# A change to a kernel

A Trainium2 kernel in Tile for eight cores. Each change is traced through the code before it is run; then its result is given, and at the end why.

## The inputs

From the reference program:

~~~python
kernel_name = 'mk_adj_resnorm_d1_adj_r2_dffa20'
_drawn_inputs = setup_float32
def setup_float32(seed: int=0):
    np.random.seed(seed)
    _w = jnp.asarray
    def _rec_inputs():
        import jax
        import jax.numpy as jnp
        _gk = jax.random.key(0)
        x = -0.0002928 + 1 * jax.random.normal(jax.random.fold_in(_gk, 1), (8192, 128), jnp.float32)
        _w = (1.0 + jnp.arange(8192, dtype=jnp.float32)) ** (-0.5)
        _w = _w / _w.mean()
        _pij = jnp.clip(0.000976562 * _w[:, None] * _w[None, :], 0.0, 1.0)
        _a = jax.random.uniform(jax.random.fold_in(_gk, 2), (8192, 8192)) < _pij
        _a = jnp.logical_or(_a, jnp.eye(8192, dtype=bool))
        _af = _a.astype(jnp.float32)
        _af = _af * jax.random.uniform(jax.random.fold_in(_gk, 3), (8192, 8192), jnp.float32, 0.05, 6.10351e-05)
        adj = _af
        return (x, adj)
    x, adj = _rec_inputs()
    def _L0_gnn_setup():
        import jax, jax.numpy as jnp
        import numpy as np
        N_NODES = 8192
        D_FEAT = 128
        key = jax.random.key(0)
        k1, k2, k3, k4 = jax.random.split(key, 4)
        X = jax.random.normal(k1, (N_NODES, D_FEAT), dtype=jnp.float32)
        A_hat = jax.random.uniform(k2, (N_NODES, N_NODES), dtype=jnp.float32) / N_NODES
        w = jax.random.uniform(k3, (N_NODES,), dtype=jnp.float32)
        W_agg = jax.random.normal(k4, (D_FEAT, D_FEAT), dtype=jnp.float32) / np.sqrt(D_FEAT)
        return {'X': X, 'A_hat': A_hat, 'w': w, 'W_agg': W_agg}
    _L0_gnn_all = _L0_gnn_setup()
    _L0_gnn_in = {k: v for k, v in _L0_gnn_all.items() if k in ('w', 'W_agg')}
    del _L0_gnn_all
    return {'x': x, 'adj': adj, 'L0_gnn_w': _L0_gnn_in['w'], 'L0_gnn_W_agg': _L0_gnn_in['W_agg']}
def setup_float32(seed=0):
    import zlib
    import numpy as np
    out = dict(_drawn_inputs(seed))
    spreads = {}
    factors = {}
    for name, (base, spread) in spreads.items():
        noise = np.random.default_rng([zlib.crc32(name.encode()), seed]).standard_normal(out[name].shape)
        drawn = base * np.exp(spread * noise) if base else spread * noise
        out[name] = jnp.asarray(drawn.astype(out[name].dtype))
    for name, factor in factors.items():
        out[name] = (out[name] * factor).astype(out[name].dtype)
    return out
def setup_inputs():
    return {k: jnp.asarray(v).astype(jnp.bfloat16) for k, v in setup_float32(0).items()}
~~~

## The kernel

This version passes the check below.

~~~python
import concourse.bass as bass
import concourse.tile as tile
from concourse import mybir
from concourse.libnrt import (
    PhysicalAddress,
    get_dma_mask_from_physical,
    logical_to_physical_core_id,
)
FP32 = mybir.dt.float32
BF16 = mybir.dt.bfloat16
ALU = mybir.AluOpType
ACTF = mybir.ActivationFunctionType
ENG = mybir.EngineType
N_CORES = 8
N = 8192
D = 128
HALF = N // 2
PAIR_ROWS = 2048
EPS = 1e-5
class Chunk:
    def __init__(self, name, off, n):
        self.name, self.off, self.n = name, off, n
        self.own, self.p = n // 2, n // 4
class Direct:
    def __init__(self, name, off, n):
        self.name, self.off, self.n, self.k = name, off, n, n // 32
SHARED = [Chunk("a0", 0, 512), Chunk("a1", 512, 512), Chunk("a2", 1024, 512), Chunk("b", 1536, 384)]
DIRECT = [Direct("d0", 1920, 96), Direct("d1", 2016, 32)]
D_OFF = DIRECT[0].off
D_ROWS = PAIR_ROWS - D_OFF
def input_shard_spec():
    return {"adj": (("core_a", "core_b"), "hbm")}
def route(arm, rank):
    lead = arm.logical - arm.logical % N_CORES
    target = logical_to_physical_core_id(lead + rank, arm.node_id_4, trn_type="TRN2")
    mask = get_dma_mask_from_physical(arm.pa.phys, target)
    return PhysicalAddress.from_phys(target), mask
def arrivals(arm, ranks):
    lead = arm.logical - arm.logical % N_CORES
    total = 0
    for r in ranks:
        src = logical_to_physical_core_id(lead + r, arm.node_id_4, trn_type="TRN2")
        total += get_dma_mask_from_physical(src, arm.pa.phys).bit_count()
    return total
def kernel(tc: tile.TileContext, ins: dict, outs: list) -> None:
    nc = tc.nc
    with (
        tc.sbuf_pool(name="const", bufs=1) as cpool,
        tc.sbuf_pool(name="araw", bufs=20) as apool,
        tc.sbuf_pool(name="work", bufs=3) as work,
        tc.sbuf_pool(name="tp", bufs=3) as tpool,
        tc.psum_pool(name="pagg", bufs=3) as pagg,
        tc.psum_pool(name="pout", bufs=2) as pout,
        tc.psum_pool(name="psig", bufs=1) as psig,
    ):
        part = {
            c.name: cpool.tile([128, c.own], BF16, name=f"part_{c.name}") for c in SHARED
        }
        recv = {
            c.name: cpool.tile([c.p, N_CORES, 2, D], BF16, name=f"recv_{c.name}") for c in SHARED
        }
        for d in DIRECT:
            recv[d.name] = cpool.tile([128, 2, 4, d.n], BF16, name=f"recv_{d.name}")
            nc.vector.memset(recv[d.name][:], 0.0)
        shared = [t[:] for t in part.values()] + [t[:] for t in recv.values()]
        with (
            tc.collective(
                replica_groups=[list(range(N_CORES))],
                shared_outs=shared,
                sems=2 * len(SHARED) + len(DIRECT),
            ) as cc,
            tc.manual_schedule(
                engines={ENG.DVE, ENG.PE, ENG.Activation, ENG.SP, ENG.Pool}
            ),
        ):
            Body(tc, cc, ins, outs[0], part, recv, cpool, apool, work, tpool, pagg, pout, psig).run()
class Body:
    def __init__(self, tc, cc, ins, out, part, recv, cpool, apool, work, tpool, pagg, pout, psig):
        self.tc, self.nc, self.cc = tc, tc.nc, cc
        self.ins, self.out, self.part, self.recv = ins, out, part, recv
        self.cpool, self.apool, self.work, self.tpool = cpool, apool, work, tpool
        self.pagg, self.pout, self.psig = pagg, pout, psig
        names = [c.name for c in SHARED]
        self.xsem = {n: cc.sems[i] for i, n in enumerate(names)}
        gathered = names + [d.name for d in DIRECT]
        self.gsem = {n: cc.sems[len(names) + i] for i, n in enumerate(gathered)}
        self.hooks = []
        self.y, self.mv, self.rs = {}, {}, {}
    def setup(self):
        nc, cpool = self.nc, self.cpool
        x, w, wagg = self.ins["x"], self.ins["L0_gnn_w"], self.ins["L0_gnn_W_agg"]
        pid = nc.partition_id()
        h = pid & 1
        pair = nc.s_assert_within(pid >> 1, 0, 3)
        self.h, self.is0 = h, pid == 0
        self.x_sb = [cpool.tile([128, 16, D], BF16, name=f"x_sb{m}") for m in range(2)]
        x_half = x[bass.ds(h * HALF, HALF), :].rearrange("(q m r u) f -> m q r (u f)", q=4, m=2, r=32)
        for m in range(2):
            nc.scalar.dma_start(self.x_sb[m][:], x_half[m])
        x2row = x[:, :].rearrange("(q k) f -> q (k f)", k=2)
        w2row = w[:].rearrange("(q k) -> q k", k=2)
        base = pair * (PAIR_ROWS // 2) + h
        na = SHARED[0].p * 3
        w_row = cpool.tile([1, D_ROWS], BF16, name="w_row")
        nc.gpsimd.dma_start(
            w_row[:], w[bass.ds(pair * PAIR_ROWS + D_OFF, D_ROWS)].unsqueeze(0)
        )
        b = SHARED[3]
        wo_a = cpool.tile([128, 3, 2], BF16, name="wo_a")
        wo_b = cpool.tile([b.p, 1, 2], BF16, name="wo_b")
        wo_d = {d.name: cpool.tile([128, d.k], BF16, name=f"wo_{d.name}") for d in DIRECT}
        xo_a = cpool.tile([128, 3, 2 * D], BF16, name="xo_a")
        xo_b = cpool.tile([b.p, 1, 2 * D], BF16, name="xo_b")
        xo_d = {d.name: cpool.tile([128, d.k, D], BF16, name=f"xo_{d.name}") for d in DIRECT}
        w_sb = self.w_sb = cpool.tile([D, D], BF16, name="w_sb")
        with nc.allow_non_contiguous_dma(reason="per-row scalars"):
            nc.gpsimd.dma_start(
                wo_a[:], w2row[bass.ds(base, na, step=2)].rearrange("(s p) k -> p s k", s=3)
            )
            nc.gpsimd.dma_start(wo_b[:, 0], w2row[bass.ds(base + b.off // 2, b.p, step=2)])
            for d in DIRECT:
                nc.gpsimd.dma_start(
                    wo_d[d.name][:],
                    bass.AP(tensor=w, offset=d.off, ap=[[PAIR_ROWS, 4], [d.k, 32], [1, d.k]]),
                )
        nc.gpsimd.dma_start(w_sb[:], wagg[:, :])
        nc.gpsimd.dma_start(
            xo_a[:], x2row[bass.ds(base, na, step=2)].rearrange("(s p) c -> p s c", s=3)
        )
        nc.gpsimd.dma_start(xo_b[:, 0], x2row[bass.ds(base + b.off // 2, b.p, step=2)])
        for d in DIRECT:
            nc.gpsimd.dma_start(
                xo_d[d.name][:],
                bass.AP(
                    tensor=x, offset=d.off * D, ap=[[PAIR_ROWS * D, 4], [d.k * D, 32], [1, d.k * D]]
                ),
            )
        eps_sb = self.eps_sb = cpool.tile([128, 1], FP32, name="eps_sb")
        nc.gpsimd.memset(eps_sb[:], EPS)
        ones = cpool.tile([1, 128], BF16, name="ones")
        nc.gpsimd.memset(ones[:], 1.0)
        sg_a = cpool.tile([128, 3, 2], FP32, name="sg_a")
        sg_b = cpool.tile([b.p, 1, 2], FP32, name="sg_b")
        nc.scalar.activation(sg_a[:], wo_a[:], ACTF.Sigmoid)
        nc.scalar.activation(sg_b[:], wo_b[:], ACTF.Sigmoid)
        sn_a = cpool.tile([128, 3, 2], FP32, name="sn_a")
        sn_b = cpool.tile([b.p, 1, 2], FP32, name="sn_b")
        nc.scalar.activation(sn_a[:], wo_a[:], ACTF.Sigmoid, scale=-1.0)
        nc.scalar.activation(sn_b[:], wo_b[:], ACTF.Sigmoid, scale=-1.0)
        sn_d = {d.name: cpool.tile([128, d.k], FP32, name=f"sn_{d.name}") for d in DIRECT}
        for d in DIRECT:
            nc.scalar.activation(sn_d[d.name][:], wo_d[d.name][:], ACTF.Sigmoid, scale=-1.0)
        pw = self.psig.tile([128, D_ROWS], FP32, name="pw")
        nc.tensor.matmul(pw[:], lhsT=ones[:], rhs=w_row[:], start=True, stop=True)
        self.s_bc = cpool.tile([128, D_ROWS], FP32, name="s_bc")
        nc.scalar.activation(self.s_bc[:], pw[:], ACTF.Sigmoid)
        warm = cpool.tile([128, 1], FP32, name="warm")
        nc.scalar.activation(warm[:], eps_sb[:], ACTF.Sqrt)
        self.sg, self.x2 = {}, {}
        for i, c in enumerate(SHARED):
            if c is b:
                xo, sn, self.sg[c.name] = xo_b[:, 0], sn_b[:, 0], sg_b[:, 0]
            else:
                xo, sn, self.sg[c.name] = xo_a[:, i], sn_a[:, i], sg_a[:, i]
            self.keep(c.name, c.p, 2, xo.rearrange("p (k f) -> p k f", k=2), sn)
        for d in DIRECT:
            self.keep(d.name, 128, d.k, xo_d[d.name][:], sn_d[d.name][:])
        self.yo = {c.name: self.cpool.tile([c.p, 2, D], BF16, name=f"yo_{c.name}") for c in SHARED}
        for d in DIRECT:
            self.yo[d.name] = self.cpool.tile([128, d.k, D], BF16, name=f"yo_{d.name}")
    def keep(self, name, p, k, xo, sn):
        nc = self.nc
        nc.gpsimd.tensor_scalar(sn, sn, 1.0, None, ALU.add)
        x2 = self.cpool.tile([p, k, D], FP32, name=f"x2_{name}")
        for j in range(k):
            nc.gpsimd.tensor_scalar(x2[:, j], xo[:, j], sn[:, j : j + 1], None, ALU.mult)
        self.x2[name] = x2
    def swap(self, c, agp):
        for arm in self.tc.SwitchCoreId([ENG.Pool], n=512):
            rank = arm.logical % N_CORES
            pa, mask = route(arm, rank ^ 1)
            self.cc.remote_dma(
                self.part[c.name][:], agp[:, 1 - rank % 2],
                remote_sem=self.xsem[c.name],
                pid=pa.pnc, routing_id=pa.rid, dma_engine_mask=mask,
            )
            self.cc.wait_inc(
                self.xsem[c.name], arrivals(arm, [rank ^ 1]), acquire=[self.part[c.name][:]]
            )
    def gather(self, name, src, slot):
        dst = self.recv[name]
        for arm in self.tc.SwitchCoreId([ENG.Pool], n=512):
            rank = arm.logical % N_CORES
            pa, mask = route(arm, 0)
            self.cc.remote_dma(
                slot(dst, rank), src,
                remote_sem=self.gsem[name],
                pid=pa.pnc, routing_id=pa.rid, dma_engine_mask=mask,
            )
            if rank == 0:
                self.cc.wait_inc(
                    self.gsem[name], arrivals(arm, range(N_CORES)), acquire=[dst[:]]
                )
    def load(self, src, cols):
        raw = self.apool.tile([128, cols], BF16, name="raw", tag=f"raw{cols}",
                              bufs=20 if cols == 1024 else 2)
        self.nc.sync.dma_start(raw[:], src)
        return raw
    def transpose(self, dst, raw, ms):
        pairs = raw[:].bitcast(FP32).rearrange("p (m r b) -> p m b r", m=ms, r=32)
        flat = dst.rearrange("p t c e -> p (t c e)").bitcast(FP32)
        self.nc.vector.transpose(flat.rearrange("p (m b c) -> p m b c", m=ms, b=8), pairs)
    def unit(self, off, n, pieces=1):
        nc, g = self.nc, n // 32
        adj = self.ins["adj"]
        nt, cols = 32 // pieces, 1024 // pieces
        ps = self.pagg.tile([128, 128], FP32, name="ps")
        for m in range(pieces):
            t_sb = self.tpool.tile([128, g, nt // 2, 32, 2], BF16, name="t_sb",
                                   tag=f"t{g}_{pieces}", bufs=3 if g == 4 else pieces)
            for i in range(g):
                src = adj[off + 32 * i : off + 32 * i + 32, :].rearrange("c (q m) -> q c m", q=4)
                raw = self.load(src[:, :, m * cols : (m + 1) * cols], cols)
                self.transpose(t_sb[:, i], raw, 2 // pieces)
                self.groups += 1.0 / pieces
                self.run_hooks()
            for tt in range(nt):
                t = m * nt + tt
                nc.tensor.matmul(
                    ps[:, :n], lhsT=self.x_sb[t // 16][:, t % 16],
                    rhs=t_sb[:, :, tt // 2, :, tt % 2],
                    start=(t == 0), stop=(t == 31),
                )
        return ps
    def run_hooks(self):
        while self.hooks and self.hooks[0][0] <= self.groups:
            self.hooks.pop(0)[1]()
    def at(self, lag, fn):
        self.hooks.append((self.groups + lag, fn))
        self.hooks.sort(key=lambda e: e[0])
    def project(self, c, agp):
        nc, p = self.nc, c.p
        po = self.pout.tile([128, 2, D], FP32, name="po")
        for k in range(2):
            mine = agp[:, bass.ds(self.h, 1), :].rearrange("f o (p k) -> f (o k) p", k=2)[:, k]
            nc.tensor.matmul(po[:p, k], lhsT=mine, rhs=self.w_sb[:], start=True, stop=False)
            other = self.part[c.name][:].rearrange("f (p k) -> f k p", k=2)[:, k]
            nc.tensor.matmul(po[:p, k], lhsT=other, rhs=self.w_sb[:], start=False, stop=True)
        z = self.work.tile([128, 2, D], FP32, name="z")
        for k in range(2):
            nc.scalar.activation(
                z[:p, k], po[:p, k], ACTF.Relu, scale=self.sg[c.name][:, k : k + 1]
            )
        self.y[c.name] = z
    def stats(self, name, p, k):
        nc = self.nc
        y = self.y[name]
        st = self.work.tile([128, 3, 6], FP32, name="st")
        mv = self.work.tile([128, 3, 2], FP32, name="mv")
        rs = self.work.tile([128, 3], FP32, name="rs")
        for j in range(k):
            nc.vector.bn_stats(st[:p, j], y[:p, j])
        for j in range(k):
            nc.vector.bn_aggr(mv[:p, j], st[:p, j])
        nc.scalar.activation(rs[:p, :k], mv[:p, :k, 1], ACTF.Sqrt, bias=self.eps_sb[:p])
        self.mv[name], self.rs[name] = mv, rs
    def shared_stats(self, c):
        z = self.y[c.name]
        self.nc.vector.tensor_tensor(z[: c.p], z[: c.p], self.x2[c.name][:], ALU.add)
        self.stats(c.name, c.p, 2)
    def normalise(self, name, p, k):
        nc = self.nc
        mv, rs, y = self.mv[name], self.rs[name], self.y[name]
        nb = self.work.tile([128, 3], FP32, name="nb")
        nc.vector.reciprocal(rs[:p, :k], rs[:p, :k])
        nc.vector.scalar_tensor_tensor(
            nb[:p, :k], mv[:p, :k, 0], -1.0, rs[:p, :k], ALU.mult, ALU.mult
        )
        for j in range(k):
            nc.scalar.activation(
                self.yo[name][:, j], y[:p, j], ACTF.Identity,
                bias=nb[:p, j : j + 1], scale=rs[:p, j : j + 1],
            )
    def shared_finish(self, c):
        self.normalise(c.name, c.p, 2)
        self.gather(c.name, self.yo[c.name][:], lambda dst, r: dst[:, r])
    def shared_chunk(self, c, lags):
        agp = self.work.tile([128, 2, c.own], BF16, name="agp", tag=f"agp{c.n}", bufs=2)
        for s in range(c.n // 128):
            ps = self.unit(c.off + 128 * s, 128)
            self.nc.scalar.copy(
                agp[:, :, 64 * s : 64 * s + 64].rearrange("f h (p k) -> f p h k", k=2),
                ps[:].rearrange("f (p h k) -> f p h k", h=2, k=2),
            )
        self.swap(c, agp)
        self.last_agp = agp
        for lag, fn in zip(
            lags,
            (lambda: self.project(c, agp), lambda: self.shared_stats(c), lambda: self.shared_finish(c)),
        ):
            self.at(lag, fn)
    def direct_evac(self, d, ps):
        ag = self.work.tile([128, d.n], BF16, name=f"ag_{d.name}", bufs=1)
        o = d.off - D_OFF
        self.nc.vector.tensor_tensor(
            ag[:], ps[:, : d.n], self.s_bc[:, o : o + d.n], ALU.mult
        )
        self.gather(d.name, ag[:], lambda dst, r: dst[:, r % 2, r // 2])
    def direct_project(self, d):
        nc = self.nc
        po = self.pout.tile([128, d.k, D], FP32, name=f"po_{d.name}", bufs=1)
        for b in range(d.k):
            for hh in range(2):
                lhsT = self.recv[d.name][:, hh].rearrange("f q (i k) -> f k (q i)", k=d.k)[:, b]
                nc.tensor.matmul(
                    po[:, b], lhsT=lhsT, rhs=self.w_sb[:],
                    start=(hh == 0), stop=(hh == 1),
                )
        self.po_d = getattr(self, "po_d", {})
        self.po_d[d.name] = po
    def direct_stats(self, d):
        y = self.work.tile([128, d.k, D], FP32, name=f"y_{d.name}", bufs=1)
        self.nc.vector.scalar_tensor_tensor(
            y[:], self.po_d[d.name][:], 0.0, self.x2[d.name][:], ALU.max, ALU.add
        )
        self.y[d.name] = y
        self.stats(d.name, 128, d.k)
    def direct_last(self, d):
        nc = self.nc
        mv, rs, y = self.mv[d.name], self.rs[d.name], self.y[d.name]
        nc.vector.reciprocal(rs[:, : d.k], rs[:, : d.k])
        for j in range(d.k):
            nc.vector.tensor_scalar(
                self.yo[d.name][:, j], y[:, j], mv[:, j, 0:1], rs[:, j : j + 1],
                ALU.subtract, ALU.mult,
            )
    def store_shared(self, c):
        dst = bass.AP(
            tensor=self.out, offset=c.off * D,
            ap=[[4 * D, c.p], [PAIR_ROWS * D, 4], [1, 4 * D]],
        )
        src = self.recv[c.name][:].rearrange("p (q h) k f -> p q (h k f)", h=2)
        self.nc.sync.dma_start(dst, src, cond=self.is0)
    def store_direct(self, d):
        dst = bass.AP(
            tensor=self.out, offset=d.off * D,
            ap=[[PAIR_ROWS * D, 4], [d.k * D, 32], [1, d.k * D]],
        )
        self.nc.sync.dma_start(
            dst, self.yo[d.name][:].rearrange("p k f -> p (k f)"), cond=self.is0
        )
    def run(self):
        self.groups = 0.0
        self.setup()
        a0, a1, a2, b = SHARED
        d0, d1 = DIRECT
        for c in (a0, a1):
            self.shared_chunk(c, (8, 10, 11))
        self.shared_chunk(a2, (8, 10, 11))
        self.shared_chunk(b, (99, 99, 99))
        self.hooks = []
        agp_b = self.last_agp
        ps0 = self.unit(d0.off, d0.n)
        ps1 = self.unit(d1.off, d1.n, 2)
        self.direct_evac(d0, ps0)
        self.direct_evac(d1, ps1)
        self.project(b, agp_b)
        self.shared_stats(b)
        self.direct_project(d0)
        self.direct_project(d1)
        self.shared_finish(b)
        self.direct_stats(d0)
        self.normalise(d0.name, 128, d0.k)
        self.direct_stats(d1)
        self.direct_last(d1)
        for c in SHARED:
            self.store_shared(c)
        self.store_direct(d0)
        self.store_direct(d1)
~~~

## The check

Each version is built for the chip and then run in the instruction-level simulator with its race detector on. The run must end, and the outputs must be finite and agree with the reference within bounds. A version can fail by a data race, a semaphore race, a deadlock, NaN or inf, wrong values, a read of memory that it has not written, or a refusal by the build. The simulator fills memory that was never written with NaN and refuses most reads of bytes that still belong to an earlier tile. Tile gives a tile its slot at its first write; tiles of one tag take their slots in the order in which the code first writes them, while other ready work may be reordered; a deadlock over slots is found when the kernel is built. The race detector takes semaphore waits and drains, with what follows from them, as order. Queue order serves between TensorE's matmuls and transposes, except in the row-tile case below; on another engine it does not order a compute instruction's write after an earlier compute instruction's read, whatever the distance. It also counts as data races, when nothing orders them, two engines on one PSUM bank and 32-partition quadrant, reads included; two matmuls from different row tiles of one tiling mode into one bank and quadrant; and two Pool instructions in which different Q7 cores both read or both write the same 16 partitions, the cores being counted from each operand's start partition. A wait on an engine's compute instruction covers its earlier compute instructions. Most reads of SBUF or PSUM bytes last written under another tensor's name are refused, padding included.

## Change 1, to the kernel above

~~~diff
--- before.py
+++ after.py
@@ -203,24 +203,28 @@
                 )
     def load(self, src, cols):
         raw = self.apool.tile([128, cols], BF16, name="raw", tag=f"raw{cols}",
-                              bufs=20 if cols == 1024 else 2)
+                              bufs=7 if cols == 1024 else 2)
         self.nc.sync.dma_start(raw[:], src)
         return raw
+    def group_src(self, row):
+        return self.ins["adj"][row : row + 32, :].rearrange("c (q m) -> q c m", q=4)
     def transpose(self, dst, raw, ms):
         pairs = raw[:].bitcast(FP32).rearrange("p (m r b) -> p m b r", m=ms, r=32)
         flat = dst.rearrange("p t c e -> p (t c e)").bitcast(FP32)
         self.nc.vector.transpose(flat.rearrange("p (m b c) -> p m b c", m=ms, b=8), pairs)
     def unit(self, off, n, pieces=1):
         nc, g = self.nc, n // 32
-        adj = self.ins["adj"]
         nt, cols = 32 // pieces, 1024 // pieces
         ps = self.pagg.tile([128, 128], FP32, name="ps")
         for m in range(pieces):
             t_sb = self.tpool.tile([128, g, nt // 2, 32, 2], BF16, name="t_sb",
                                    tag=f"t{g}_{pieces}", bufs=3 if g == 4 else pieces)
             for i in range(g):
-                src = adj[off + 32 * i : off + 32 * i + 32, :].rearrange("c (q m) -> q c m", q=4)
-                raw = self.load(src[:, :, m * cols : (m + 1) * cols], cols)
+                if self.early:
+                    raw = self.early.pop(0)
+                else:
+                    src = self.group_src(off + 32 * i)
+                    raw = self.load(src[:, :, m * cols : (m + 1) * cols], cols)
                 self.transpose(t_sb[:, i], raw, 2 // pieces)
                 self.groups += 1.0 / pieces
                 self.run_hooks()
@@ -334,13 +338,13 @@
                 self.yo[d.name][:, j], y[:, j], mv[:, j, 0:1], rs[:, j : j + 1],
                 ALU.subtract, ALU.mult,
             )
-    def store_shared(self, c):
+    def store_shared(self, c, queue):
         dst = bass.AP(
             tensor=self.out, offset=c.off * D,
             ap=[[4 * D, c.p], [PAIR_ROWS * D, 4], [1, 4 * D]],
         )
         src = self.recv[c.name][:].rearrange("p (q h) k f -> p q (h k f)", h=2)
-        self.nc.sync.dma_start(dst, src, cond=self.is0)
+        queue.dma_start(dst, src, cond=self.is0)
     def store_direct(self, d):
         dst = bass.AP(
             tensor=self.out, offset=d.off * D,
@@ -351,14 +355,14 @@
         )
     def run(self):
         self.groups = 0.0
+        self.early = [self.load(self.group_src(32 * i), 1024) for i in range(4)]
         self.setup()
         a0, a1, a2, b = SHARED
         d0, d1 = DIRECT
         for c in (a0, a1):
-            self.shared_chunk(c, (8, 10, 11))
-        self.shared_chunk(a2, (8, 10, 11))
-        self.shared_chunk(b, (99, 99, 99))
-        self.hooks = []
+            self.shared_chunk(c, (10, 12, 13))
+        self.shared_chunk(a2, (10, 12, 13))
+        self.shared_chunk(b, ())
         agp_b = self.last_agp
         ps0 = self.unit(d0.off, d0.n)
         ps1 = self.unit(d1.off, d1.n, 2)
@@ -373,7 +377,8 @@
         self.normalise(d0.name, 128, d0.k)
         self.direct_stats(d1)
         self.direct_last(d1)
-        for c in SHARED:
-            self.store_shared(c)
+        for c in (a0, a1, a2):
+            self.store_shared(c, self.nc.sync)
+        self.store_shared(b, self.nc.scalar)
         self.store_direct(d0)
         self.store_direct(d1)
~~~

### Trace

1. Hunks in order.
- `load`: tag `raw1024` goes from 20 slots to 7; `raw512` stays at 2.
- `group_src(row)`: new helper that returns the rearranged adj rows.
- `unit`: takes a tile from `self.early` while that list is non-empty, otherwise loads as before.
- `store_shared`: takes a `queue` argument.
- `run`: four loads are issued before `setup()`. The lags of a0, a1 and a2 become (10, 12, 13). Chunk b gets `()`, and `self.hooks = []` goes.
- Final stores: a0, a1 and a2 stay on `nc.sync`; b moves to `nc.scalar`.

2. Do the early tiles hold the right rows? `[self.load(self.group_src(32 * i), 1024) for i in range(4)]` loads rows 0, 32, 64 and 96. The first unit is `unit(0, 128)` of a0: g = 4, pieces = 1, cols = 1024, and i = 0..3 wants `off + 32 * i` = 0, 32, 64, 96. `self.early.pop(0)` yields them in that order, and the list is empty before s = 1.
The old slice for m = 0 was `src[:, :, 0:1024]`. With "c (q m) -> q c m", q = 4, the new source omits that slice. The passing code has nt = 32 blocks of 128 nodes, that is 4096 columns per core, so m spans 1024 and the slice was the whole axis. The shapes agree: [4, 32, 1024] into [128, 1024].

3. Are the names ready? `__init__` sets `apool`, `nc` and `ins`, and `load` uses nothing from `setup()`. `self.early` is assigned before the first `unit`. The early DMAs write under the same tile objects that `raw[:].bitcast(FP32)` later reads, so the written bytes and the name match.

4. Can seven slots deadlock? Early tiles take slots 0..3. Unit a0 s = 0 then transposes all four without a new load. The load at s = 1, i = 0 is the fifth tile (slot 4), then 5 and 6. The eighth tile (s = 1, i = 3) needs slot 0, whose only reader is the transpose of row group 0, earlier in the code on DVE. In the middle, load number j waits on the transpose of number j - 7, always earlier. Last, d0's three loads are numbers 61 to 63, waiting on transposes 54 to 56.
SP carries only these loads and the `raw512` loads before the final stores. A DVE stall in `shared_stats` therefore delays loads, but nothing that the stall waits on lies later in the code. No cycle can form.
The slot waits come from Tile's tracking of the transposes, so a reload of slot 0 is ordered after its read. Space falls by 13 slots of 2048 bytes per partition.

5. Hooks by number. Each of a0, a1 and a2 adds 16 groups, b adds 12, d0 adds 3, and d1 adds 0.5 twice.
- a0 ends at 16: hooks at 26, 28, 29, inside a1 (17..32).
- a1 ends at 32: hooks at 42, 44, 45, inside a2 (33..48).
- a2 ends at 48: hooks at 58, 60, 61. Chunk b covers 49..60, so project and stats run in b.
Does the finish at 61 get lost? The removed `self.hooks = []` would have dropped it, but that line is gone. The first group of d0 raises `groups` to 61 and `run_hooks` pops it, so `gather("a2")` is issued. For b, `zip((), ...)` adds no hook, and the explicit `project(b)`, `shared_stats(b)` and `shared_finish(b)` still run exactly once.

6. The finish of a2 now falls after `swap(b)`, so the Pool order becomes swap a2, swap b, gather a2, gather d0, gather d1, gather b. Could this hang across cores? Every rank walks the same Python code, hence the same order. Swap b waits for the partner's remote DMA from agp b, which needs the partner's loads, transposes, matmuls and ACT copies, plus its Pool having passed swap a2. None of that needs gather a2. Rank 0's wait in gather a2 needs all ranks to send it, and each does once its swap b ends. No loop.

7. Semaphores: `xsem` and `gsem` have one semaphore per chunk, 4 + 6 = 10, as `2 * len(SHARED) + len(DIRECT)` gives. Reordering mixes no counts: swap b's arrivals can only raise `xsem["b"]`, gather a2's only `gsem["a2"]`.

8. Rotating buffers under the later hooks. `agp512` has 2 slots: a2's agp is first written after its s = 0 unit, at group 36, and reuses a0's slot, last read by project(a0) at 26. That still precedes it.
z, st, mv and rs have three slots. b's versions reuse a0's, whose last use was at 29. d1's mv and rs reuse a2's, last used at 61, while d1's stats come after both units. All earlier in the code, so the releases are met.
`po` has two slots: a2 takes a0's, already read by the Relu issued inside project(a0) at 26; b takes a1's.

9. PSUM: 3 (`ps`) + 2 (`po`) + 2 (`po_d0`, `po_d1`) + 1 (`pw`) = 8 banks, unchanged. Project a2 at 58 writes its own bank while b's `ps` sits in another. The ACT Relu follows the project matmuls as a tracked dependency.

10. ACT order near the move: Sqrt for a2 (group 60), copy of b's last unit, Identity for a2 (61), Relu for b. The Identity reads `rs` after DVE's reciprocal, a cross-engine dependency that Tile tracks. DVE reaches that reciprocal just after d0's first transpose. Its wait for Sqrt a2 rests on earlier work only.

11. Is the ACT store legal? The Trainium skill's page on DMA says that a DMA issued from ACT is HWDGE, the same as from SP, and this one is a plain bf16 copy. `cond=self.is0` comes from `pid == 0`; values of the same `pid` already serve ACT (`bass.ds(h * HALF, HALF)` in the x loads), PE and Pool. How the builder lowers `cond` per engine is not printed, but ACT is among the listed manual engines.

12. Is the ACT store ordered after the arrivals? `recv["b"]` is acquired by rank 0's `wait_inc(..., acquire=[dst[:]])` on Pool, and the DMA's read of that tile depends on it wherever it is issued. The other ranks have a false `cond`. It stands after every compute instruction on ACT, so the wait holds up nothing that gather b needs: its normalise is earlier.

13. Do the stores on two queues collide in `out`? Within each 2048-row block b writes rows 1536 to 1536 + 4·96 - 1 = 1919. a0..a2 write 0..1535, d0 1920..2015 and d1 2016..2047. These are disjoint, so no order between queues is needed.

14. Weighing: no fault found. The riskiest new access is the ACT-issued read of `recv["b"]`; the `acquire=[dst[:]]` in `gather` closes it. The next is the late a2 finish, closed by d0's first group reaching 61 with no hook clear in between. The forecast is that the version passes.

Verdict before the run: it passes the check (chance of passing: 90 in 100).

### Result

The version passed the check.

## Why change 1 passed

A near version read memory that it had not written, or went out of bounds:

~~~text
concourse.bass_interp.WorkerFailure: Worker process crashed during simulation: 1 (exit code 1)
Worker 1 raised RuntimeError: Attempt to read data for sbuf tensor recv_a2_121 (id: 12) accessed memory that's uninitialized
~~~

From that version to this one:

~~~diff
--- before.py
+++ after.py
@@ -363,6 +363,5 @@
             self.shared_chunk(c, (10, 12, 13))
         self.shared_chunk(a2, (10, 12, 13))
-        self.shared_chunk(b, (99, 99, 99))
-        self.hooks = []
+        self.shared_chunk(b, ())
         agp_b = self.last_agp
         ps0 = self.unit(d0.off, d0.n)
~~~

The likeliest break is the gather of chunk a2. With lags (10, 12, 13), a2 registers its hooks when `groups` is 48, so they fall due at 58, 60 and 61. Chunk b has 3 units of 4 groups and ends at 60, so `project` and `shared_stats` run inside b, and `shared_finish(a2)` is still queued when b returns. It must survive until d0's first group makes `groups` 61.

Here it does: `self.shared_chunk(b, ())` adds no hooks, and no list clear follows. `run_hooks` in d0's unit pops the finish, which calls `self.gather` for a2.

The near version kept `self.shared_chunk(b, (99, 99, 99))` and `self.hooks = []`. That clear was meant for b's dummy hooks, but it also threw away a2's finish at 61. `gather("a2")` was never emitted, so nothing wrote `recv_a2`; in `kernel` only the DIRECT receive tiles get a memset. The message names `recv_a2` as uninitialized; the reader is likely the store in `store_shared`, the only code that reads a shared receive tile.

The original lags (8, 10, 11) put the finish at 59, before the clear, which protected the passing kernel. The rule comes from the code's group count and from the message.

On a chip. No chip run of this version is shown, and a pass in the simulator leaves that open.

The trace in hindsight. Step 5 decided it: it counts 58, 60, 61 against b's end at 60 and names the removed clear as what would have dropped the finish.

Step 6 is false where it says "Swap b waits for the partner's remote DMA", and where it speaks of "Rank 0's wait in gather a2" and of each rank sending "once its swap b ends", as if these waits held Pool. `wait_inc` here only declares the count and holds no engine; later accesses to `part` or, on rank 0, `recv` wait. The conclusion of no loop still stands.

Step 11 rested on the unprinted lowering of `cond` on ACT; the pass settles that the builder and simulator accept it. Step 2 inferred the 4096 columns of each core's shard, which the pass also bears out.

To carry over. When the lags of deferred work are raised, recount each hook's due group against every point that clears the hook list, and check that the call which fills each receive buffer is still emitted.
